# A change to a kernel

A Trainium2 kernel in raw Bass. Each change is traced through the code before it is run; then its result is given, and at the end why.

## The inputs

The reference program's inputs, by name, type and shape:

~~~text
L0_attn_hidden_states: float32 [8, 512, 512]
L0_attn_w_q: float32 [512, 512]
L0_attn_w_kv: float32 [64, 512]
L0_attn_w_proj: float32 [512, 512]
L0_attn_b_proj: float32 [512]
L0_ffn_gate_w: float32 [32, 512]
L0_ffn_gate_bias: float32 [32]
L0_ffn_fc1_w: float32 [256, 512]
L0_ffn_fc2_w: float32 [512, 256]
L0_ffn_w1: float32 [32, 256, 256]
L0_ffn_w2: float32 [32, 256, 256]
L0_ffn_shared_up_w: float32 [1024, 512]
L0_ffn_shared_down_w: float32 [512, 1024]
~~~

## The kernel

This version passes the check below. Parts that the changes do not touch are left out, as marked.

~~~python
import numpy as np
import concourse.bass as bass
from concourse import mybir
from contextlib import ExitStack
F32 = mybir.dt.float32
F32R = mybir.dt.float32r
U32 = mybir.dt.uint32
I32 = mybir.dt.int32
ALU = mybir.AluOpType
ACT = mybir.ActivationFunctionType
AX = mybir.AxisListType
P = 128
B, S, D = 8, 512, 512
T = B * S
TB = S // P
G = T // P
# ... lines 17 to 19 left out
NG, GE = 4, 8
# ... lines 21 to 45 left out
def three(pe, out, lhs, rhs, first, last):
    (lh, ll), (rh, rl) = lhs, rhs
    pe.matmul(out, ll, rh, start=first, stop=False)
# ... lines 49 to 68 left out
def front(nc, x, consts, fc1g, xnt_hi, xnt_lo, rows, cst, logits, spare, xn):
    with ExitStack() as ctx:
        def sb(name, shape, dt=F32):
            return ctx.enter_context(nc.sbuf_tensor(name, shape, dt))
        def sem(name):
            return ctx.enter_context(nc.semaphore(name))
# ... lines 75 to 98 left out
        hi_made, lo_made = sem("f_hi_made"), sem("f_lo_made")
# ... lines 100 to 109 left out
        def first(i):
            return isinstance(i, int) and i == 0
        @block.sync
        def _(sp):
            for s_ in xnt_saved:
                sp.sem_inc(s_, 16 * BASE)
            def load(i, u):
                if not first(i):
# ... lines 118 to 120 left out
            def store_halves(i, u):
                sp.wait_ge(lo_made, after(i, u, KC, KC))
# ... lines 123 to 130 left out
        def _(act):
# ... lines 132 to 143 left out
            def high(i, u):
                act.wait_ge(xnt_done, after(i, u, TB, TB))
                if not first(i):
# ... lines 147 to 150 left out
            def latent(i, u):
                if not first(i):
                    act.wait_ge(xl_saved[u % R], xl_stored(i, u - R))
                act.wait_ge(lg_made, after(i, u - R, TB, TB))
                for t in range(TB):
                    act.wait_ge(fc_done, after(i, u, TB, t + 1))
                    nc.scalar.activation(xl[u % R][:, t, :], pf[t][:, 0:FG], ACT.Copy).then_inc(xl_made, 1)
                act.wait_ge(xl_made, after(i, u, TB, TB))
                act.dma_start(rows[bass.ds(i * R * S + u * S, S), 0:LAT].rearrange("(i p) l -> p i l", p=P),
                              xl[u % R][:, :, 0:LAT]).then_inc(xl_saved[u % R], 16)
            in_a_row(((0, root), (1, high), (2, latent)), B, R)
            act.wait_ge(cst_in, 16)
        @block.tensor
        def _(pe):
            pe.sem_inc(xnt_done, BASE)
            pe.sem_inc(fc_done, BASE)
            pe.wait_ge(ident_in, 16)
            def turn(i, u):
                pe.wait_ge(lo_made, after(i, u, KC, 0))
                for t in range(TB):
                    pe.wait_ge(xn_made, after(i, u, TB, t + 1))
                    for c in range(KC):
                        mm = pe.transpose(pt[c][:, t * P:(t + 1) * P], xn[:, t, c * P:(c + 1) * P], ident)
                    mm.then_inc(xnt_done, 1)
            def multiply(i, u):
                if first(i) and u == 0:
                    pe.wait_ge(wlo_made, 1)
                pe.wait_ge(lo_made, after(i, u, KC, KC))
                for t in range(TB):
                    pe.wait_ge(xl_made, after(i, u - 1, TB, t + 1))
                    for c in range(KC):
                        tok = slice(t * P, (t + 1) * P)
                        mm = three(pe, pf[t][:, 0:FG], (hi[u % R][:, c, tok], lo[u % R][:, c, tok]),
                                   (whi[:, c, :], wlo[:, c, :]), c == 0, c == KC - 1)
                    mm.then_inc(fc_done, 1)
            in_a_row(((1, turn), (2, multiply)), B, R)
        @block.vector
        def _(dve):
            for s_ in (veps_made, xn_made, lo_made, lg_made, chain):
                dve.sem_inc(s_, BASE)
            NC = 3 * TB
            def statistics(i, u):
                dve.wait_ge(x_in[u], i * 16 + 16)
                for t in range(TB):
                    nc.vector.bn_stats(stats[:, t, :], xt[u][:, t, :]).then_inc(chain, 1)
                dve.wait_ge(chain, after(i, u, NC, 4))
                dve.wait_ge(xn_made, after(i, u, TB, 0))
                dve.sem_inc(passed, 1)
                for t in range(TB):
                    nc.vector.bn_aggr(mv[:, t, :], stats[:, t, :]).then_inc(chain, 1)
                dve.wait_ge(chain, after(i, u, NC, 8))
                nc.vector.tensor_scalar(veps[:, :], mv[:, :, 1], EPS, None, ALU.add).then_inc(veps_made, 1)
            def normalise(i, u):
                dve.wait_ge(half_made, after(i, u, 1, 1))
                dve.wait_ge(veps_made, after(i, u, 1, 1))
                nc.vector.reciprocal(tmp[:, :], half[:, :]).then_inc(chain, 1)
                dve.wait_ge(chain, after(i, u, NC, 9))
                nc.vector.tensor_tensor(tmp[:, :], tmp[:, :], veps[:, :], ALU.mult).then_inc(chain, 1)
                dve.wait_ge(chain, after(i, u, NC, 10))
                nc.vector.scalar_tensor_tensor(out=tmp[:, :], in0=tmp[:, :], scalar=0.25, in1=half[:, :],
                                               op0=ALU.mult, op1=ALU.add).then_inc(chain, 1)
                dve.wait_ge(chain, after(i, u, NC, 11))
                nc.vector.reciprocal(rstd[:, :], tmp[:, :]).then_inc(chain, 1)
                dve.wait_ge(chain, after(i, u, NC, 12))
                for t in range(TB):
                    dve.wait_ge(xnt_done, after(i, u, TB, t + 1 - TB))
                    nc.vector.tensor_scalar(xn[:, t, :], xt[u][:, t, :], mv[:, t, 0:1], rstd[:, t:t + 1],
                                            ALU.subtract, ALU.mult).then_inc(xn_made, 1)
            def low(i, u):
                dve.wait_ge(fc_done, after(i, u - R, TB, TB))
                if not first(i):
                    dve.wait_ge(xnt_saved[u % R], stored(i, u - R))
                for c in range(KC):
                    dve.wait_ge(hi_made, after(i, u, KC, c + 1))
                    nc.vector.tensor_tensor(lo[u % R][:, c, :], pt[c][:, :], hi[u % R][:, c, :].bitcast(F32),
                                            ALU.subtract).then_inc(lo_made, 1)
            def copy_logits(i, u):
                for t in range(TB):
                    dve.wait_ge(xl_made, after(i, u, TB, t + 1))
                    nc.vector.tensor_copy(logits[:, bass.ds(i * R * TB + (u * TB + t), 1), :],
                                          xl[u % R][:, t:t + 1, LAT:FG]).then_inc(lg_made, 1)
            dve.wait_ge(whi_made, 1)
            nc.vector.tensor_tensor(wlo[:, :, :], wst[:, :, :], whi[:, :, :].bitcast(F32), ALU.subtract).then_inc(wlo_made, 1)
            in_a_row(((0, statistics), (1, low), (0, normalise), (2, copy_logits)), B, R)
# ... lines 235 to 246 stand in the diff
                 ot, biased, picked_r, within_r, row, one_bank):
        self.nc, self.cst, self.bias, self.rows, self.xs = nc, cst, bias, rows, xs
        self.slots_sb, self.pads_sb, self.empty = slots_sb, pads_sb, empty
        self.experts_dram, self.shifts_dram = experts_dram, shifts_dram
        self.weights, self.bank = weights, one_bank
        def by_expert(flat):
            return flat.rearrange("p (g e) -> p g e", e=E)
        self.score, self.biased, self.other = logits, biased, by_expert(ot[:, 512:1536])
        self.large, self.small = ot[:, 0:512], ot[:, 1536:2048]
        self.ties, self.beats = (a.rearrange("p (g a b) -> p g a b", a=NG, b=NG) for a in (self.large, self.small))
        self.tagged = ot[:, 512:512 + G * (E + 1)].rearrange("p (g e) -> p g e", e=E + 1)
        self.block_sum = ot[:, 1568:1568 + NBLOCK * E].rearrange("p (b e) -> p b e", e=E)
        self.value = by_expert(ot[:, 1536:2048])
        self.owner = ot[:, 1536:1536 + 9 * E].rearrange("p (t e) -> p t e", e=E)
        self.bia, self.ones = ot[:, 1536:1536 + E], row[0][:, 0:P]
        self.first_g, self.twice_g = row[1][:, 0:128], row[1][:, 128:256]
        self.top8 = row[1][:, 0:G * TOPK].rearrange("p (g k) -> p g k", k=TOPK)
        self.token_sum = row[1][:, 256:288]
        small = row[0]
        self.tiles = [small[:, 0:48], small[:, 48:96]]
        self.count, self.start, self.start1 = small[:, 96:128], small[:, 128:160], small[:, 160:192]
        self.count_i, self.end_i = small[:, 192:224].bitcast(I32), small[:, 224:256].bitcast(I32)
        self.pad = [small[:, 0:32], small[:, 192:224]]
        self.expert_f, self.due_f, self.shift_f = small[:, 256:265], small[:, 265:271], small[:, 271:274]
        self.expert_i, self.due_i, self.shift_i = (small[:, c:c + 3].bitcast(I32) for c in (274, 277, 280))
# ... lines 272 to 278 stand in the diff
        self.ranked, self.rank_read = sem("r_ranked"), sem("r_rank_read")
        self.ones_made, self.rounded, self.x_in = sem("r_ones_made"), sem("r_rounded"), sem("r_x_in")
        self.empty_made, self.tail_sent = sem("r_empty_made"), sem("r_tail_sent")
        self.weighed, self.tagged_saved = sem("r_weighed"), sem("r_tagged_saved")
        self.slots_made, self.pads_made = sem("r_slots_made"), sem("r_pads_made")
        self.expert_made, self.expert_saved = sem("r_expert_made"), sem("r_expert_saved")
        self.linked = 0
# ... lines 286 to 302 stand in the diff
        sp.wait_ge(self.weighed, 1)
        sp.dma_start(self.rows[:, LAT:ROW].rearrange("(g p) r -> p g r", p=P), self.tagged).then_inc(self.tagged_saved, 16)
    def save_tables(self, sp):
        sp.wait_ge(self.expert_made, 1)
        for at_, of in ((EXPERT_AT, self.expert_i), (DUE_AT, self.due_i)):
            sp.dma_start(self.experts_dram[at_:at_ + 3 * P].rearrange("(p q) -> p q", p=P), of).then_inc(self.expert_saved, 16)
        sp.dma_start(self.experts_dram[END_AT:NTABLE].rearrange("(a n) -> a n", a=1), self.end_i[0:1, :]).then_inc(self.expert_saved, 16)
        sp.dma_start(self.shifts_dram.rearrange("(p q) -> p q", p=P), self.shift_f).then_inc(self.expert_saved, 16)
    def low_parts(self, pool):
        nc, empty = self.nc, self.empty
        nc.gpsimd.memset(empty[:, :], 0.0).then_inc(self.empty_made, 1)
        pool.wait_ge(self.empty_made, 1)
        nc.gpsimd.tensor_copy(empty[:, ROW - 1:ROW].bitcast(U32), self.cst[:, COL["spare"]]).then_inc(self.empty_made, 1)
        pool.wait_ge(self.empty_made, 2)
        pool.dma_start(self.xs[FULL_TILES * P:SLOTS, :].rearrange("(a p) r -> p a r", p=P),
                       empty[:, :].unsqueeze(1).broadcast_to([P, E - 1, ROW])).then_inc(self.tail_sent, 16)
        for k, piece in enumerate(PIECES):
            pool.wait_ge(self.hi_made, k + 1)
            nc.gpsimd.tensor_tensor(self.part(3, piece), self.part(1, piece), self.part(2, piece).bitcast(F32),
                                    ALU.subtract).then_inc(self.lo_made, 1)
    def exponentials(self, act):
        nc = self.nc
        nc.scalar.activation(self.score, self.score, ACT.Exp, scale=-1.0).then_inc(self.exp_made, 1)
        act.wait_ge(self.ones_made, 1)
        nc.scalar.activation(self.ones_r[:, :], self.ones, ACT.Copy).then_inc(self.rounded, 1)
# ... lines 328 to 334 stand in the diff
    def count_tokens(self, pe):
        pe.wait_ge(self.summed, 1)
        pe.wait_ge(self.rounded, 2)
        picked, within = self.blocks(self.picked_r), self.blocks(self.within_r)
        out = self.bank[:, 0:NBLOCK * E].rearrange("p (b e) -> p b e", e=E)
        pe.matmul(out, self.ones_r[:, :], within[:, :, 0, :], start=True, stop=False)
        pe.matmul(out, self.ones_r[:, :], within[:, :, 3, :], start=False, stop=False)
        pe.matmul(out, self.ones_r[:, :], picked[:, :, 3, :], start=False, stop=True).then_inc(self.counted, 1)
    def rank(self, pe, h):
        pe.wait_ge(self.rank_read, h)
        half = slice(h * NBLOCK // 2, (h + 1) * NBLOCK // 2)
        picked, within = self.blocks(self.picked_r)[:, half], self.blocks(self.within_r)[:, half]
        out = self.bank.rearrange("p (b r e) -> p b r e", r=SHIFT_BLOCK, e=E)
        pe.matmul(out, self.tri_r[:, :], picked, start=True, stop=False)
        pe.matmul(out, self.ones_r[:, :], within[:, :, 0:1, :].broadcast_to([P, NBLOCK // 2, SHIFT_BLOCK, E]), start=False, stop=False)
        pe.matmul(out[:, :, 1:4, :], self.ones_r[:, :], within[:, :, 1:4, :], start=False, stop=True).then_inc(self.ranked, 1)
    def link(self, dve, ins):
        self.linked += 1
        ins.then_inc(self.chain, 1)
        dve.wait_ge(self.chain, self.linked)
    def sigmoid(self, dve):
        nc, link = self.nc, lambda ins: self.link(dve, ins)
        score, biased = self.score, self.biased
        nc.vector.memset(self.ones, 1.0).then_inc(self.ones_made, 1)
        dve.wait_ge(self.exp_made, 1)
        dve.wait_ge(self.b_in, 16)
        link(nc.vector.tensor_scalar(score, score, 1.0, None, ALU.add))
        link(nc.vector.reciprocal(score, score))
        link(nc.vector.tensor_tensor(biased, score, self.bia.unsqueeze(1).broadcast_to([P, G, E]), ALU.add))
    def add_groups(self, dve):
        nc, link = self.nc, lambda ins: self.link(dve, ins)
        biased, other = self.biased, self.other
        flat = "p g e -> p (g e)"
        n = GE // 2
        first, second = biased.rearrange("p g (n e) -> p (g n) e", e=GE), None
        large, small = self.large, self.small
        while n:
            to = [a[:, 0:G * NG * n].rearrange("p (m e) -> p m e", e=n) for a in (large, small)]
            lower, upper = first[:, :, 0:n], first[:, :, n:2 * n]
            if second is None:
                nc.vector.tensor_tensor(to[0], lower, upper, ALU.max)
                link(nc.vector.tensor_tensor(to[1], lower, upper, ALU.min))
            else:
                between = other[:, :, :].rearrange(flat)[:, 0:G * NG * n].rearrange("p (m e) -> p m e", e=n)
                nc.vector.tensor_tensor(to[0], lower, upper, ALU.max)
                nc.vector.tensor_tensor(between, lower, upper, ALU.min)
                link(nc.vector.tensor_tensor(to[1], second[:, :, 0:n], second[:, :, n:2 * n], ALU.max))
                link(nc.vector.tensor_tensor(to[1], between, to[1], ALU.max))
            first, second = to
            large, small = self.large, self.small
            if n == 4:
                large, small = (other[:, :, :].rearrange(flat)[:, c:c + G * NG * 2] for c in (512, 768))
            n //= 2
        link(nc.vector.tensor_tensor(self.first_g, first.rearrange("p m e -> p (m e)"), second.rearrange("p m e -> p (m e)"), ALU.add))
    def compare_groups(self, dve):
        nc, link = self.nc, lambda ins: self.link(dve, ins)
        group = self.first_g.rearrange("p (g n) -> p g n", n=NG)
        mine = group.unsqueeze(3).broadcast_to([P, G, NG, NG])
        theirs = group.unsqueeze(2).broadcast_to([P, G, NG, NG])
        earlier = (self.cst[:, COL["earlier"]].rearrange("p (a b) -> p a b", a=NG).unsqueeze(1)
                   .broadcast_to([P, G, NG, NG]))
        link(nc.vector.tensor_tensor(self.ties, theirs, mine, ALU.is_equal))
        nc.vector.tensor_tensor(self.beats, theirs, mine, ALU.is_gt)
        link(nc.vector.tensor_tensor(self.ties, self.ties, earlier, ALU.mult))
        link(nc.vector.tensor_tensor(self.beats, self.beats, self.ties, ALU.add))
    def drop_groups(self, dve):
        nc, link = self.nc, lambda ins: self.link(dve, ins)
        link(nc.vector.tensor_reduce(self.twice_g, self.beats.rearrange("p g a b -> p (g a) b"), AX.X, ALU.add))
        link(nc.vector.tensor_scalar(self.twice_g, self.twice_g, float(TOPG), -BIG, ALU.is_ge, ALU.mult))
        members = self.biased.rearrange("p g (n e) -> p (g n) e", e=GE)
        link(nc.vector.tensor_tensor(members, members, self.twice_g.unsqueeze(2).broadcast_to([P, G * NG, GE]), ALU.add))
    def find_largest(self, dve):
        for g in range(G):
            last = self.nc.vector.max(self.top8[:, g, :], self.biased[:, g, :])
        self.link(dve, last)
    def mark_largest(self, dve, h):
        for g in range(h * G // 2, (h + 1) * G // 2):
            last = self.nc.vector.match_replace(out=self.other[:, g, :], in_to_replace=self.top8[:, g, :],
                                                in_values=self.biased[:, g, :], imm_value=BIG)
        self.link(dve, last)
# ... lines 415 to 438 left out
    def lay_out(self, dve):
# ... lines 440 to 448 left out
        for n, k in enumerate((1, 2, 4, 8, 16)):
# ... lines 450 to 506 left out
PTC = {0: (0, 0), 1: (512, 128), 3: (896, 384), 2: (1024, 256)}
# ... lines 508 to 519 left out
U_AT = {n: k for k, n in enumerate(U_ORDER)}
def middle(nc, sems, x, bproj, xnt_hi, xnt_lo, xh, xlo, rows, wq, wkv, wproj, wup, wdown, cst, slots_sb, pads_sb, empty, xs, sums, partial,
           logits, biased, picked, ot_flat, bias, experts_dram, shifts_dram, wproj_dram, weights):
    with ExitStack() as ctx:
        def sb(name, shape, dt=F32):
            return ctx.enter_context(nc.sbuf_tensor(name, shape, dt))
        def sem(name):
            return sems.enter_context(nc.semaphore(name))
# ... lines 528 to 532 left out
        (wkv_hi, wkv_lo), (down_hi, down_lo) = [[w.rearrange("p (c n) -> p c n", c=c) for w in pair]
                                                for pair, c in ((wkv, KC), (wdown, SC))]
        (wq_hi, wq_lo), (up_hi, up_lo) = [[w.rearrange("p (n c m) -> p n c m", c=KC, m=P) for w in pair] for pair in (wq, wup)]
# ... lines 536 to 568 left out
        qk_copied, hi_made = sem("m_qk_copied"), sem("m_hi_made")
        exp_done, relu_made, sqhi_made = sem("m_exp_done"), sem("m_relu_made"), sem("m_sqhi_made")
        ta_out, tb_out, o_out = sem("m_ta_out"), sem("m_tb_out"), sem("m_o_out")
        rot_step, rotated, lo_made, v_made = sem("m_rot_step"), sem("m_rotated"), sem("m_lo_made"), sem("m_v_made")
# ... lines 573 to 583 left out
        routing = Routing(nc, sb, sem, weights, bias, logits, rows, slots_sb, pads_sb, empty, xs, experts_dram, shifts_dram, cst,
# ... lines 585 to 589 left out
        def queries_before(b, name):
            c = int(name[1:])
            return before(b if c else b + 1, c)
        def before(b, c):
            return (b, c - 1) if c else (b - 1, KC - 1)
        def sp_program(sp):
            def load_tokens(b, h):
                tok = slice(h * SHALF, (h + 1) * SHALF)
                for to, src, landed in ((xh, xnt_hi, xh_in), (xlo, xnt_lo, xlo_in)):
                    sp.dma_start(to[:, :, tok].bitcast(F32),
                                 src[bass.ds(b, 1)].rearrange("a p c s -> (a p) c s")[:, :, tok]).then_inc(landed, 16)
            def stack(b, c, turn):
# ... lines 602 to 606 left out
                for j in range(HC):
# ... lines 608 to 611 left out
                    if j == 0:
                        sp.wait_ge(lo_made, at(turn, NQK, QK_AT[f"q{c}"] + 1))
# ... lines 614 to 617 left out
            routing.load_inputs(sp, ((xh, xnt_hi), (xlo, xnt_lo)))
            stack(0, 0, -1)
            sp.dma_start(bp[:, :], bproj.partition_broadcast(P)).then_inc(bp_in, 16)
            def turn(b, last):
# ... lines 622 to 626 left out
                if b == 0:
                    routing.save_weights(sp)
# ... lines 629 to 633 left out
                if b == 0:
                    routing.save_tables(sp)
# ... lines 636 to 639 left out
                if b == 0:
                    sp.wait_ge(routing.tagged_saved, 16)
                    sp.wait_ge(routing.expert_saved, 64)
# ... lines 643 to 645 left out
            for landed, value in (*((a, stacked(B - 1, 2 + u)) for u in range(2) for a in qs_in[u]),
                                  (xh_in, 32 * (B - 1)), (xlo_in, 32 * (B - 1))):
                sp.wait_ge(landed, value)
        def pool_program(pool):
            routing.low_parts(pool)
            for a in sums:
                pool.dma_start(a[T:T + SPARE, :], empty[:, 0:LAT]).then_inc(zeroed, 16)
            pool.wait_ge(routing.slots_made, 2)
            pool.wait_ge(routing.pads_made, 1)
            pool.wait_ge(routing.tagged_saved, 16)
            pool.wait_ge(routing.expert_saved, 64)
            pool.wait_ge(routing.tail_sent, 16)
# ... lines 658 to 688 left out
        def act_program(act, load_first_rows):
# ... lines 690 to 694 left out
            def copy_out(b, name):
                act.wait_ge(u_done, at(b, NU, U_AT[name] + 1))
                if name == "kv":
                    act.wait_ge(v_made, at(b, 1, 0))
                    act.wait_ge(lo_made, at(b, NQK, QK_AT["kv"] + 1 - NQK))
                else:
# ... lines 701 to 703 left out
                    act.wait_ge(lo_made, at(b, NQK, QK_AT[name] if name in ("q2", "q3") else 0 if name == "q1" else QK_AT["q3"] + 1))
                nc.scalar.activation((kv if name == "kv" else q)[:, :], psU[:, :], ACT.Copy).then_inc(qk_copied, 1)
            def high(b, name):
# ... lines 707 to 710 left out
                else:
                    c = int(name[1:])
                    bb, cc = before(b if c else b + 1, c)
# ... lines 714 to 716 left out
            routing.exponentials(act)
            routing.high_parts(act, 0, SPLIT_FIRST)
            for name in ("q0", "kv"):
                copy_out(-1, name)
            routing.high_parts(act, SPLIT_FIRST, SPLIT_NEXT)
            for name in ("q0", "kv"):
                high(-1, name)
            routing.high_parts(act, SPLIT_NEXT, SPLIT_BEFORE)
            def batch(b, first):
                def exps(h, i):
                    k = h * TB + ROWS.index(i)
# ... lines 728 to 731 left out
                    nc.scalar.activation(cols, cols, ACT.Exp, bias=low[:, h % 2, i:i + 1], scale=-1.0,
# ... lines 733 to 743 left out
                def keep(c):
                    act.wait_ge(pv_done, at(b, KC, c + 1))
                    act.wait_ge(y_done, at(b, 4, 0))
                    if first and c == 1:
                        act.wait_ge(routing.tagged_saved, 16)
# ... lines 749 to 763 left out
                for s in range(NSLOT):
# ... lines 765 to 768 left out
                    if s == 2 and not first:
# ... lines 770 to 776 left out
                    if first and PROJ_AT <= s < PROJ_AT + KC:
# ... lines 778 to 787 left out
                    if first:
                        k = SPLIT_BEFORE + SPLIT_A_SLOT * s
                        routing.high_parts(act, k, k + SPLIT_A_SLOT)
# ... lines 791 to 806 left out
        def dve_program(dve):
            dve.sem_inc(rot_step, BASE - 2 * 3)
            dve.sem_inc(rotated, BASE - 2)
            dve.sem_inc(lo_made, BASE - 2)
# ... lines 811 to 829 left out
            def low_part(b, name):
                dve.wait_ge(hi_made, at(b, NQK, QK_AT[name] + 1))
                dve.wait_ge(rotated, at(b, NQK, QK_AT[name] + 1))
                if name == "kv":
                    nc.vector.tensor_tensor(ks[HD:2 * HD, :], kv[HD:2 * HD, :], ks[HD:2 * HD, :].bitcast(F32),
                                            ALU.subtract).then_inc(lo_made, 1)
                else:
                    c = int(name[1:])
                    bb, cc = before(b if c else b + 1, c)
                    for j in range(HC):
                        dve.wait_ge(qs_in[cc % 2][j], stacked(bb, cc))
                    nc.vector.tensor_tensor(qlo[:, :], q[:, :], qhi[:, :].bitcast(F32), ALU.subtract).then_inc(lo_made, 1)
# ... lines 842 to 847 left out
            routing.sigmoid(dve)
            routing.add_groups(dve)
# ... lines 850 to 854 left out
            def batch(b, first):
                def mask_and_min(h, i):
                    k = h * TB + ROWS.index(i)
# ... lines 858 to 884 left out
                for s in range(NSLOT):
# ... lines 886 to 895 left out
                    if s in (0, 1) and not first:
# ... lines 897 to 906 left out
                    if first and PROJ_AT < s <= PROJ_AT + KC:
# ... lines 908 to 911 left out
                    if first:
                        if s == 0:
                            routing.compare_groups(dve)
                            routing.drop_groups(dve)
                            routing.find_largest(dve)
                        if s == 4:
                            routing.mark_largest(dve, 0)
                            routing.mark_largest(dve, 1)
                        if s == 5:
                            routing.pick(dve)
                            routing.weigh(dve)
                            routing.sum_blocks(dve)
                        if s == COUNT_SLOT:
                            routing.lay_out(dve)
                        if s in RANK_SLOTS:
                            routing.place(dve, RANK_SLOTS.index(s))
                        if s == 12:
                            routing.pads(dve)
                            routing.tables(dve)
                    if 5 <= s < 5 + TB:
                        add_bias(b, s - 5)
                for c in range(KC):
                    dve.wait_ge(oh_made, b * KC + c + 1)
                    nc.vector.tensor_tensor(ol[:, c, :], psO[:, :] if c == KC - 1 else ot[:, c, :], oh[:, c, :].bitcast(F32),
                                            ALU.subtract).then_inc(ol_made, 1)
                if b < B - 1:
                    rotate(b, "q0")
                    low_part(b, "q0")
                    rotate(b, "kv")
                    low_part(b, "kv")
                add_result(b, 4)
                add_result(b, 5)
                if b < B - 1:
                    place_values(b)
            def add_bias(b, i):
                dve.wait_ge(res_in, b * 16 + 16)
                if b == 0:
                    dve.wait_ge(bp_in, 16)
                nc.vector.tensor_tensor(res[:, i, :], res[:, i, :], bp[:, :], ALU.add).then_inc(res_made, 1)
            def add_result(b, n):
                k, i = n % 8 // 2, n % 2
                if k < 2:
                    dve.wait_ge(y_step, at(b, NH, 8 * k + 8))
                    dve.wait_ge(res_made, at(b, TB, TB))
                else:
                    dve.wait_ge(y_done, at(b, 4, n // 8 * 4 + 2 * k + i - 3))
                    dve.wait_ge(y_out, at(b, 8, n - 3))
                r_ = res[:, 2 * (k % 2) + i, :]
                nc.vector.tensor_tensor(r_, psY[i][:, :], r_, ALU.add).then_inc(y_out, 1)
            for b in range(B):
                batch(b, b == 0)
            add_result(B, -2)
            add_result(B, -1)
        def pe_program(pe):
            for s_ in (s_done, t_done, pv_done, y_step, y_done):
                pe.sem_inc(s_, BASE)
            pe.sem_inc(u_done, BASE - 3)
            def bank_free(b, name):
                k = U_AT[name]
                last, back = (U_ORDER[k - 1], 0) if k else (U_ORDER[-1], 1)
                if last.startswith("up"):
                    pe.wait_ge(relu_made, at(b, NH, int(last[2:]) + 1))
                elif last == "vt":
                    pe.wait_ge(v_made, at(b, 1, 1 - back))
                else:
                    pe.wait_ge(qk_copied, at(b, NQK, QK_AT[last] + 1))
            def project(b, name, whi, wlo):
                bank_free(b, name)
                if name == "q0" and b >= 0:
                    pe.wait_ge(xh_in, b * 32 + 32)
                    pe.wait_ge(xlo_in, b * 32 + 32)
                for c in range(KC):
                    mm = three(pe, psU[:, :], (whi[:, c, :], wlo[:, c, :]), (xh[:, c, :], xlo[:, c, :]),
                               c == 0, c == KC - 1)
                mm.then_inc(u_done, 1)
            def queries(b, n):
                if b <= 0:
                    pe.wait_ge(routing.lo_made, PIECE_AT["wq", n])
                project(b, f"q{n}", wq_hi[:, n, :, :], wq_lo[:, n, :, :])
            def turn_values(b):
                bank_free(b, "vt")
                pe.wait_ge(rotated, at(b, NQK, QK_AT["kv"] + 1))
                for i in range(TB):
                    mm = pe.transpose(psU[:, i * P:(i + 1) * P], kv[:, i * P:(i + 1) * P], ident)
# ... lines 996 to 1001 stand in the diff
                def up(s):
                    tok = slice(s // 8 * SHALF, (s // 8 + 1) * SHALF)
                    bank_free(b, f"up{s}")
                    if first and s < 8:
                        pe.wait_ge(routing.lo_made, PIECE_AT["wup", s])
                    for c in range(KC):
                        mm = three(pe, psU[:, 0:SHALF], (up_hi[:, s % 8, c, :], up_lo[:, s % 8, c, :]),
                                   (xh[:, c, tok], xlo[:, c, tok]), c == 0, c == KC - 1)
                    mm.then_inc(u_done, 1)
                def down(s):
                    if first and s < 8:
                        pe.wait_ge(routing.lo_made, PIECE_AT["wdown", s])
                    pe.wait_ge(sqhi_made, at(b, NH, s + 1))
                    pe.wait_ge(sqlo_made, at(b, NH, s + 1))
                    if s % 8 == 0:
                        pe.wait_ge(y_out, at(b, 8, s // 8 * 2))
                    for i in range(2):
                        tok = slice(i * P, (i + 1) * P)
                        mm = three(pe, psY[i][:, :], (sqhi[:, s % 2, tok], sqlo[:, s % 2, tok]),
                                   (down_hi[:, s % 8, :], down_lo[:, s % 8, :]), s % 8 == 0, s % 8 == 7)
                    mm.then_inc(y_step, 1)
                def scores(h, i):
                    k = h * TB + ROWS.index(i)
                    c = h // HC
                    if i == ROWS[0]:
                        pe.wait_ge(qs_in[c % 2][h % HC], stacked(b, c))
                        if h == 0:
                            pe.wait_ge(lo_made, at(b, NQK, 0))
                            pe.wait_ge(hi_made, at(b, NQK, 0))
                    pe.wait_ge(s_out, at(b, NH * TB, k - 1))
                    n = max((i + 1) * P, 2 * P)
                    pe.matmul(psS[k % 2][:, 0:n], qs[:, (b * NH + h) % QR, i * P:(i + 1) * P], ks[:, 0:n],
                              start=True, stop=True).then_inc(s_done, 1)
                def transposes(h, g):
                    if g == 0:
                        pe.wait_ge(scaled, at(b, NH, h + 1))
                        pe.wait_ge(ta_out, at(b, 2 * NH, 2 * h))
                        todo = [(0, 0, i) for i in range(4)]
                    elif g == 1:
                        pe.wait_ge(tb_out, at(b, NH, h))
                        todo = [(1, 1, i) for i in range(1, 4)] + [(1, 3, 3)]
                    else:
                        pe.wait_ge(ta_out, at(b, 2 * NH, 2 * h + 1))
                        todo = [(0, 2, i) for i in range(2, 4)]
                    for bank, j, i in todo:
                        first, query = PTC[j]
                        to = (first + i * P - query) % 512
                        mm = pe.transpose(psT[bank][:, to:to + P], sc[:, h % 2, SPC[i] + j * P:SPC[i] + (j + 1) * P], ident)
                    mm.then_inc(t_done, 1)
                def values(c, key_tiles):
                    last = HC * c + HC - 1
                    for j in key_tiles:
                        if j == 0:
                            pe.wait_ge(ta_out, at(b, 2 * NH, 2 * last + 1))
                            pe.wait_ge(o_out, at(b, KC, c))
                            if b == 0 and c == 1:
                                pe.wait_ge(routing.count_read, 1)
                            if b == 0 and c == 2:
                                pe.wait_ge(routing.rank_read, 2)
                            if c == 0:
                                pe.wait_ge(v_made, at(b, 1, 0))
                                if b > 0:
                                    pe.wait_ge(ol_made, b * KC)
                        elif j == 1:
                            pe.wait_ge(tb_out, at(b, NH, last + 1))
                        elif j == 2:
                            pe.wait_ge(ta_out, at(b, 2 * NH, 2 * last + 2))
                        first, query = PTC[j]
                        for n in range(HC):
                            mm = pe.matmul(psO[n * HD:(n + 1) * HD, query:S], vals[:, j, :], pt[:, n, first:first + S - query],
                                           start=(j == 0), stop=(j == 2), tile_position=(0, n * HD))
                    if j == 2:
                        mm.then_inc(pv_done, 1)
                for s in range(NSLOT):
                    t = s - 1
                    if s < NH:
                        scores(s, ROWS[0])
                        scores(s, ROWS[1])
                    if s >= 2:
                        down(s - 2)
                    if s in (0, 1) and not first:
# ... lines 1083 to 1097 left out
                    if first and s == COUNT_SLOT:
                        pe.wait_ge(o_out, at(b, KC, 1))
                        routing.count_tokens(pe)
                    if first and s in RANK_SLOTS:
                        pe.wait_ge(o_out, at(b, KC, 2))
                        routing.rank(pe, RANK_SLOTS.index(s))
# ... lines 1104 to 1107 left out
                if first:
# ... lines 1109 to 1131 left out
NP, RC = 5, 5
# ... lines 1133 to 1135 left out
def experts(nc, sems, ends, w1, w2, fc2, cst, experts_dram, shifts_dram, xs, both_sums, sums, partial, out):
    with ExitStack() as ctx:
        def sb(name, shape, dt=F32):
            return ctx.enter_context(nc.sbuf_tensor(name, shape, dt))
        def sem(name):
            return sems.enter_context(nc.semaphore(name))
# ... lines 1142 to 1160 left out
        part = [early[:, g, :] if g < NP else part_f[:, (g - NP) * D:(g - NP + 1) * D] for g in range(G)]
# ... lines 1162 to 1183 left out
        def landed(eng, i, u):
            eng.wait_ge(added[u % FLIGHT], i * (16 * PER // FLIGHT) + 16 * (u // FLIGHT + 1))
        def first(i, u, n):
            return isinstance(i, int) and i * PER + u < n
        def load_rows(act, i, u):
            if not first(i, u, NR):
                landed(act, i, u - NR)
# ... lines 1191 to 1195 left out
        def sp_program(sp):
            after(sp, "q_done")
            def load_part(k, q):
                cols, rows_of = slice(k * W, (k + 1) * W), slice(q * P // WP, (q + 1) * P // WP)
                for n, w in enumerate((w1, w2)):
# ... lines 1201 to 1213 left out
            sp.dma_start(shifts[:, :], shifts_dram.partition_broadcast(P)).then_inc(shifts_in, 16)
# ... lines 1215 to 1220 left out
            for k in range(AHEAD, E):
# ... lines 1222 to 1227 left out
                if g < G:
                    sp.dma_start(part[g], partial[g * P:(g + 1) * P, :]).then_inc(part_in, 16)
# ... lines 1230 to 1244 left out
        def act_program(act):
# ... lines 1246 to 1253 left out
            def turned_x(i, u):
                if u in FC2_AT:
                    act.wait_ge(fc2_in, 16)
                    c = FC2_AT.index(u)
# ... lines 1258 to 1276 left out
            def store(g):
                act.wait_ge(finished, g + 1)
                act.dma_start(out[g * P:(g + 1) * P, :], part[g]).then_inc(saved, 16)
# ... lines 1280 to 1285 left out
        def dve_program(dve):
# ... lines 1287 to 1292 left out
            def rectify(i, u):
                if u - 1 in FC2_AT:
                    c = FC2_AT.index(u - 1)
# ... lines 1296 to 1301 left out
            def weigh(i, u):
                packed = dve.value_load(table[0:1, bass.ds(i * PER + (DUE_AT + u), 1)], min_val=0, max_val=4 * E - 1)
                e = packed % E
                if not first(i, u, NY):
                    landed(dve, i, u - NY)
                for n, two_on in ((2, packed // E % 2), (3, packed // (2 * E))):
                    if not first(i, u, n + FLIGHT):
                        dve.wait_ge(added[(u - n) % FLIGHT], two_on * 16 + 16 * ((u - n) // FLIGHT))
                    elif u >= n:
                        landed(dve, i, u - n)
# ... lines 1312 to 1329 left out
            def add_partial(g):
# ... lines 1331 to 1335 left out
                nc.vector.tensor_tensor(part[g], psY[g % 2][:, :], part[g], ALU.add).then_inc(finished, 1)
# ... lines 1337 to 1343 left out
        def pool_program(pool):
            def add(i, u):
                pool.wait_ge(y_made, num(i, u, 1))
                pool.wait_ge(where_made, num(i, u, 1))
                if not first(i, u, FLIGHT):
                    landed(pool, i, u - FLIGHT)
# ... lines 1350 to 1355 left out
            for u in range(FLIGHT):
                landed(pool, 0, SLOT_TILES - FLIGHT + u)
                pool.sem_inc(passed, 1)
        def pe_program(pe):
# ... lines 1360 to 1380 left out
            def result(i, u):
                if first(i, u, 1):
# ... lines 1383 to 1445 left out
def build(nc, x, w_fc1_gate, gate_bias, wq, wkv, wproj, bproj, wup, wdown, w1, w2, wfc2, consts, out):
    xnt_hi = nc.dram_tensor("xnt_hi", (B, P, KC, S), F32, kind="Internal").ap()
    xnt_lo = nc.dram_tensor("xnt_lo", (B, P, KC, S), F32, kind="Internal").ap()
    rows = nc.dram_tensor("rows", (T, ROW), F32, kind="Internal").ap()
    slot_rows = nc.dram_tensor("slot_rows", (SLOTS, ROW), F32, kind="Internal").ap()
    experts_dram = nc.dram_tensor("tile_experts", (NTABLE,), I32, kind="Internal").ap()
    shifts_dram = nc.dram_tensor("tile_shifts", (3 * P,), F32, kind="Internal").ap()
# ... lines 1453 to 1455 left out
    with ExitStack() as ctx:
        cst = ctx.enter_context(nc.sbuf_tensor("cst", [P, NCONST], F32))
# ... lines 1458 to 1460 left out
        with ExitStack() as inner:
            def sb(name, shape, dt=F32):
                return inner.enter_context(nc.sbuf_tensor(name, shape, dt))
            named = (("wq", wq), ("wkv", wkv), ("wup", wup), ("wdown", wdown))
# ... lines 1465 to 1482 left out
            attention = middle(nc, sems, x, bproj, xnt_hi, xnt_lo, xh, xlo, rows, halves["wq"], halves["wkv"], (proj_raw, proj_hi, proj_lo), halves["wup"], halves["wdown"],
# ... lines 1484 to 1514 left out
def kernel(L0_attn_hidden_states, L0_attn_w_q, L0_attn_w_kv, L0_attn_w_proj, L0_attn_b_proj, L0_ffn_gate_w,
# ... lines 1516 to 1522 left out
    arrays = {
# ... lines 1524 to 1526 left out
        "wq": column_blocks(a(L0_attn_w_q).T),
        "wkv": columns(np.concatenate([kv[:HD], kv[:HD], kv[:HD], kv[HD:]], 0).T, KC),
        "wproj": columns(a(L0_attn_w_proj).T, KC),
        "bproj": a(L0_attn_b_proj),
        "wup": column_blocks(a(L0_ffn_shared_up_w).T),
        "wdown": columns(a(L0_ffn_shared_down_w).T, SC),
# ... lines 1533 to 1543 left out
~~~

## The check

Each version is built for the chip and then run in the instruction-level simulator with its race detector on. The run must end, and the outputs must be finite and agree with the reference within bounds. A version can fail by a data race, a semaphore race, a deadlock, NaN or inf, wrong values, a read of memory that it has not written, or a refusal by the build. The simulator fills memory that was never written with NaN and refuses most reads of bytes that still belong to an earlier tile. The race detector takes semaphore waits and drains, with what follows from them, as order. Queue order serves between TensorE's matmuls and transposes, except in the row-tile case below; on another engine it does not order a compute instruction's write after an earlier compute instruction's read, whatever the distance. It also counts as data races, when nothing orders them, two engines on one PSUM bank and 32-partition quadrant, reads included; two matmuls from different row tiles of one tiling mode into one bank and quadrant; and two Pool instructions in which different Q7 cores both read or both write the same 16 partitions, the cores being counted from each operand's start partition. A wait on an engine's compute instruction covers its earlier compute instructions. Most reads of SBUF or PSUM bytes last written under another tensor's name are refused, padding included.

## Change 1, to the kernel above

~~~diff
--- before.py
+++ after.py
@@ -235,12 +235,12 @@
 SHIFT_BLOCK = 4
 NBLOCK = G // SHIFT_BLOCK
 PIECE = 512
-PIECES = [("wkv", 0), ("wq", 0), ("wup", 0), ("wq", 1), ("wup", 1), ("wdown", 0), ("wup", 2), ("wdown", 1), ("wup", 3), ("wdown", 2),
+PIECES = [("wq", 0), ("wkv", 0), ("wup", 0), ("wq", 1), ("wup", 1), ("wdown", 0), ("wup", 2), ("wdown", 1), ("wup", 3), ("wdown", 2),
           ("wup", 4), ("wdown", 3), ("wq", 2), ("wup", 5), ("wdown", 4), ("wup", 6), ("wdown", 5), ("wup", 7), ("wdown", 6),
           ("wq", 3), ("wdown", 7)]
 PIECE_AT = {p: k + 1 for k, p in enumerate(PIECES)}
-SPLIT_FIRST, SPLIT_NEXT, SPLIT_BEFORE, SPLIT_A_SLOT = 4, 8, 10, 2
-UNDER_WAY = 5
+SPLIT_FIRST, SPLIT_NEXT, SPLIT_BEFORE, SPLIT_A_SLOT = 3, 6, 12, 2
+LANDS_WITH = [0, 1, 3, 6, 12, len(PIECES)]
 COUNT_SLOT, RANK_SLOTS = 8, (10, 11)
 class Routing:
     def __init__(self, nc, sb, sem, weights, bias, logits, rows, slots_sb, pads_sb, empty, xs, experts_dram, shifts_dram, cst,
@@ -272,7 +272,7 @@
         self.picked_r, self.within_r = picked_r, within_r
         self.picked, self.within = picked_r.bitcast(F32), within_r.bitcast(F32)
         self.ones_r, self.tri_r = sb("r_ones_r", [P, P], F32R), sb("r_tri", [P, P], F32R)
-        self.landed = [sem(f"r_landed{u}") for u in range(UNDER_WAY)]
+        self.landed = [sem(f"r_landed{u}") for u in range(len(LANDS_WITH) - 1)]
         self.hi_made, self.lo_made = sem("r_hi_made"), sem("r_lo_made")
         self.chain, self.b_in, self.exp_made, self.picked_made = sem("r_dve_chain"), sem("r_b_in"), sem("r_exp_made"), sem("r_picked_made")
         self.summed, self.counted, self.count_read = sem("r_summed"), sem("r_counted"), sem("r_count_read")
@@ -286,17 +286,16 @@
     def part(self, which, piece):
         name, n = piece
         return self.weights[name][which][:, n * PIECE:(n + 1) * PIECE]
+    def group(self, k):
+        return max(u for u, first in enumerate(LANDS_WITH[:-1]) if first <= k)
     def load_piece(self, sp, piece):
-        u, before = PIECES.index(piece) % UNDER_WAY, PIECES.index(piece) // UNDER_WAY
-        if before:
-            sp.wait_ge(self.landed[u], 16 * before)
-        sp.dma_start(self.part(1, piece), self.part(0, piece)).then_inc(self.landed[u], 16)
+        sp.dma_start(self.part(1, piece), self.part(0, piece)).then_inc(self.landed[self.group(PIECES.index(piece))], 16)
     def load_inputs(self, sp, halves):
-        sp.dma_start(self.bia, self.bias.partition_broadcast(P)).then_inc(self.b_in, 16)
-        for piece in PIECES[:2]:
-            self.load_piece(sp, piece)
+        self.load_piece(sp, PIECES[0])
         for to, src in halves:
             sp.dma_start(to[:, :, :].bitcast(F32), src[0]).then_inc(self.x_in, 16)
+        sp.dma_start(self.bia, self.bias.partition_broadcast(P)).then_inc(self.b_in, 16)
+        self.load_piece(sp, PIECES[1])
         for piece in PIECES[2:]:
             self.load_piece(sp, piece)
     def save_weights(self, sp):
@@ -328,7 +327,8 @@
         nc.scalar.activation(self.tri_r[:, :], self.cst[:, COL["tri"]], ACT.Copy).then_inc(self.rounded, 1)
     def high_parts(self, act, first, end):
         for k, piece in enumerate(PIECES[first:end], first):
-            act.wait_ge(self.landed[k % UNDER_WAY], 16 * (k // UNDER_WAY + 1))
+            u = self.group(k)
+            act.wait_ge(self.landed[u], 16 * (LANDS_WITH[u + 1] - LANDS_WITH[u]))
             self.nc.scalar.activation(self.part(2, piece), self.part(1, piece), ACT.Copy).then_inc(self.hi_made, 1)
     def blocks(self, a):
         return a.rearrange("p (b r) e -> p b r e", r=SHIFT_BLOCK)
@@ -996,6 +996,7 @@
                 mm.then_inc(u_done, 1)
             pe.wait_ge(routing.x_in, 32)
             queries(-1, 0)
+            pe.wait_ge(routing.lo_made, PIECE_AT["wkv", 0])
             project(-1, "kv", wkv_hi, wkv_lo)
             turn_values(-1)
             def batch(b, first):
~~~

### Trace

1. Hunks in order.
 - Constants: `PIECES` swaps its first two entries, so `PIECE_AT` becomes wq0 = 1, wkv0 = 2. The `SPLIT_*` constants go from 4, 8, 10, 2 to 3, 6, 12, 2. `UNDER_WAY = 5` gives way to `LANDS_WITH = [0, 1, 3, 6, 12, 21]`.
 - `self.landed`: the number of semaphores becomes `len(LANDS_WITH) - 1`.
 - `group(k)` is new. `load_piece` loses its SP wait and increments the group's semaphore.
 - `load_inputs`: the order becomes piece 0, xh and xlo, bias, piece 1, the rest.
 - `high_parts`: it waits for a group total.
 - PE: a wait on `routing.lo_made` is added before `project(-1, "kv", ...)`.

2. Piece count. The first row of `PIECES` has 10 entries, the second 9, the third 2, which makes 21: one wkv, four wq, eight wup, eight wdown. `LANDS_WITH` therefore ends in 21 and yields 5 semaphores, the same number as before.

3. `group(k)` by hand over [0, 1, 3, 6, 12]: k = 0 gives 0; 1 and 2 give 1; 3 to 5 give 2; 6 to 11 give 3; 12 to 20 give 4. The increments total 16, 32, 48, 96 and 144. The waits `16 * (LANDS_WITH[u + 1] - LANDS_WITH[u])` are 16, 32, 48, 96 and 144. Each equals the full total of its semaphore.

4. Can a group's wait be met by a mixture of increments? Several DMAs now share one semaphore in flight. The Trainium skill's page "DMA: Bandwidth & Descriptors" warns that a partial count can be filled by a later DMA's early engine completions. Here no wait uses a partial count: 32 on group 1 requires both pieces in full, and 144 on group 4 requires all nine. Nothing is loaded onto these semaphores afterwards, and they are neither cleared nor reused in the printed lines. No semaphore race follows.

5. Do the unthrottled loads overwrite anything? Each writes `self.part(1, piece)`, the columns `n*512:(n+1)*512` of the tensor of its own name, so the 21 destinations are disjoint within each name. The removed wait `sp.wait_ge(self.landed[u], 16 * before)` only said that load k - 5 had landed. It never said that ACT or Pool had consumed anything, so it protected no reuse of a buffer by a reader. It kept counts unambiguous on a rotating semaphore, and step 4 covers that purpose. Allocation of the weight tensors (lines 1465 to 1482) is left out.

6. Could later SP work have leaned on the removed waits? A later overwrite of a weight tensor must come after its consumers. They are ordered by `landed` into ACT, `hi_made` into Pool, `lo_made` into PE, and that chain includes each load's completion. The SP waits reached only piece 15, so pieces 16 to 20 already depended on that chain alone.

7. Moved loads. The bias goes into `ot[:, 1536:1536 + E]`. Its reader, the third instruction of `sigmoid`, follows `dve.wait_ge(self.b_in, 16)`, and the writes to `small` in `add_groups` follow that linked reader. xh and xlo increment `x_in` twice, and PE has `pe.wait_ge(routing.x_in, 32)`, the full total. Issue order among these loads carries no meaning for correctness, since every reader waits on its own semaphore.

8. Prologue on ACT. `high_parts(act, 0, 3)` does pieces 0 to 2 (wq0, wkv0, wup0), waiting 16, 32, 32. `hi_made` reaches 3. Pool, after `empty_made`, runs `pool.wait_ge(self.hi_made, k + 1)` in the same list order, so `lo_made` = 1 means wq0 and 2 means wkv0.

9. PE order. `queries(-1, 0)` waits for `PIECE_AT["wq", 0]` = 1. Previously that value was 2 and covered wkv as well; now it would not. Does `project(-1, "kv", ...)` read unmade halves? The added `pe.wait_ge(routing.lo_made, PIECE_AT["wkv", 0])` waits for 2. The lo value is written by Pool after `hi_made` 2, so both wkv halves are made. This closes it. The wait sits before the `bank_free` of kv, and nothing Pool does for piece 1 depends on PE.

10. Deadlock in the prologue? ACT's next step, `copy_out(-1, "q0")` and `"kv"`, needs `u_done` from those two projections. They need `lo_made` 1 and 2, and thus `hi_made` 1 and 2, which come from the three pieces already converted. Three instead of four is enough. PE then runs `turn_values`, needing `qk_copied` and `rotated`, not further pieces. `high_parts(act, 3, 6)` needs only landed loads, which SP issues without a wait, before `stack(0, 0, -1)`. `high(-1, ...)` has hidden waits in part. The printed prologue of PE demands no piece past 2, so lowering the count here from 8 to 6 starves no printed producer.

11. Batch 0. `high_parts(act, 6, 12)` runs before the batch, where 10 pieces had been ready. In slot s, k = 12 + 2s: s = 0 does 12 and 13, s = 1 does 14 and 15, s = 2 does 16 and 17, s = 3 does 18 and 19, and s = 4 takes k = 20 to 22. The slice `PIECES[20:22]` contains only piece 20. From s = 5 the slice is empty. All 21 are covered once, since 0-3, 3-6, 6-12 and 12-21 join exactly.

12. Does any slot now offer fewer pieces to PE? Before slot s's call there were 10 + 2s, and now there are min(21, 12 + 2s), never fewer than min(21, 10 + 2s). `up(s)` and `down(s)` wait through `PIECE_AT`, whose values from index 2 on are unchanged: wup0 = 3, wdown7 = 21. A cycle through ACT's slot order cannot be created here by making pieces earlier, since their conversions wait only for landed loads, which SP issues without a wait.

13. Earlier writes into `part(2, piece)`: pieces 10 and 11 are converted before slot 0, and others two pieces sooner. The destinations are per-name columns read only after `lo_made`. A conflicting user of that memory would have to stand in omitted lines, and none is printed.

14. Legality. The ACT copies and Pool subtracts keep their shapes and dtypes. The DMAs are the same plain copies on SP, and each is far below the 65,535-descriptor limit per engine. No new SBUF is used. The printed lines no longer use `UNDER_WAY`.

15. Weighing. No fault was met. The riskiest new access is PE's read of the wkv halves after the swap, closed by the added wait on `lo_made` 2. Next is the sharing of `landed`, closed by waits on exact totals. The remaining risk lies in hidden waits and allocation. The forecast is that the version passes.

Verdict before the run: it passes the check (chance of passing: 93 in 100).

### Result

The version passed the check.

## Why change 1 passed

A near version failed with a data race:

~~~text
RaceCondition: Single-core race (core 0)
READ(wkv_lo) without proper synchronization with prior op WRITE(wkv_lo) which is Pool instruction #10, but this READ is only synchronized with Pool instructions through #9.
Prior Instruction I-3016 :  PL TensorTensor wait:S[r_hi_made]>=2 out=[dt.float32r@wkv_lo_set:[[512, 128], [1, 512]]] in=[dt.float32@wkv_raw_set+512:[[1024, 128], [1, 512]], dt.float32@wkv_hi_set:[[512, 128], [1, 512]]] op=AluOpType.subtract  update:S[r_lo_made]++1
[cut]
~~~

From that version to this one:

~~~diff
--- before.py
+++ after.py
@@ -997,4 +997,5 @@
             pe.wait_ge(routing.x_in, 32)
             queries(-1, 0)
+            pe.wait_ge(routing.lo_made, PIECE_AT["wkv", 0])
             project(-1, "kv", wkv_hi, wkv_lo)
             turn_values(-1)
~~~

The swap in `PIECES` makes `PIECE_AT["wq", 0]` equal 1, where it was 2. Before the change, the wait in `queries(-1, 0)` also covered wkv, which Pool made first, so `project(-1, "kv", wkv_hi, wkv_lo)` needed no wait of its own. Now `lo_made` at 1 proves only the wq piece. The added `pe.wait_ge(routing.lo_made, PIECE_AT["wkv", 0])` waits for 2, and so for Pool's subtract into `wkv_lo`. That subtract itself waits for `hi_made` 2, which covers ACT's copy into `wkv_hi`.

The near version differs in that line alone. Its message names a read of `wkv_lo` against Pool instruction #10, the TensorTensor with `S[r_hi_made]>=2`, while the reader is ordered only through #9, likely the wq subtract. The reader is likely a matmul of `project(-1, "kv", ...)`. The rule, from the message, is that a wait covers an engine's instructions only up to the increment it counts.

The other risk, several loads sharing one `landed` semaphore, is held by waits on whole groups: 16, 32, 48, 96 and 144. The skill's DMA page warns about partial counts, and none is used here.

On a chip. No chip run of this version is shown, and a pass in the simulator leaves that open.

The trace in hindsight. The forecast was right, and by the right cause: step 9 recomputed both `PIECE_AT` values and closed the wkv read with the added wait, which the near run confirms. Two steps have a false detail. Step 13 says that the columns of `part(2, piece)` are read only after `lo_made`; PE reads them so, but Pool's subtract in `low_parts` reads them after `hi_made`, which its wait orders. Step 7 calls the bias reader "the third instruction of `sigmoid`"; after the memset, the tensor_scalar and the reciprocal, the tensor_tensor that reads `self.bia` is the fourth, and it still follows the `b_in` wait. The recounted 21 pieces, the group totals and the slot ranges hold. Steps 5, 10 and 13 rested partly on left-out lines about allocation and waits; the pass settles those doubts for the simulator only.

To carry over. When a production order is swapped and consumers wait on a position in it, recompute each position and check every consumer that had relied on an earlier consumer's larger count.
